# A change to a kernel

A Trainium2 kernel in raw Bass. Each change is traced through the code before it is run; then its result is given, and at the end why.

## The inputs

From the reference program:

~~~python
kernel_name = 'mk_perceiver_d1_seqx_r4_5c6122'
~~~

The reference program's inputs, by name, type and shape:

~~~text
x: float32 [8, 64, 256]
ctx_1024: float32 [8, 1601, 256]
L0_xattn_Wq: float32 [256, 256]
L0_xattn_bq: float32 [256]
L0_xattn_Wk: float32 [256, 256]
L0_xattn_bk: float32 [256]
L0_xattn_Wv: float32 [256, 256]
L0_xattn_bv: float32 [256]
L0_xattn_Wo: float32 [256, 256]
L0_xattn_bo: float32 [256]
L0_attn_key: float32 [4, 512, 256]
L0_attn_value: float32 [4, 512, 256]
L0_attn_in_proj_weight: float32 [768, 256]
L0_attn_out_proj_weight: float32 [256, 256]
L0_ffn_Wg: float32 [256, 8]
L0_ffn_bg: float32 [8]
L0_ffn_W1: float32 [8, 256, 1024]
L0_ffn_b1: float32 [8, 1024]
L0_ffn_W2: float32 [8, 1024, 256]
L0_ffn_b2: float32 [8, 256]
~~~

## The kernel

This version passes the check below. Parts that the changes do not touch are left out, as marked.

~~~python
from contextlib import ExitStack
import concourse.bass as bass
from concourse import mybir
F32 = mybir.dt.float32
F32R = mybir.dt.float32r
BF16 = mybir.dt.bfloat16
ACT = mybir.ActivationFunctionType
ALU = mybir.AluOpType
AX = mybir.AxisListType
P = 128
B, Q, D = 8, 64, 256
S = 1601
H, DK = 16, 16
DC = D // P
HG = P // DK
G = H // HG
PAIRS = HG // 2
TOK = B * Q
TT = TOK // P
KT = -(-S // P)
ROWS = [min(P, S - P * k) for k in range(KT)]
CW = 402
CH = [0, 400, 800, S - CW]
NC = len(CH)
EDGE = [0] + [c + CW for c in CH]
# ... lines 26 to 29 left out
STACK = len(Q_STACK) * DK
E, HID = 8, 1024
HC = HID // P
EPS = 1e-5
SCALE = 0.25
FAR = -1e30
# ... lines 36 to 41 left out
PIECES = 4
PIECE = DC * HID // PIECES
# ... lines 44 to 53 left out
FIRST_SPLIT = {0: [(0, 0), (0, 1)], 1: [(0, 2)], 2: [(0, 3)], 6: [(1, 0)], 8: [(1, 1)], 9: [(1, 2)]}
FIRST_STEPS = 12
LOAD_AT = [1, 3, 9, 12]
SHIFT_AT = KT - 1
# ... lines 58 to 64 stand in the diff
    def __init__(self, before, batch_after, chain, own=True):
        self.before = before
        self.at = {}
        self.ahead = {}
        order = []
        for s in range(STEPS):
            bi, k = divmod(s, KT)
            self.ahead[s], row = step_units(k, own, batch_after > bi, CHAIN_AT.get(s, []) if chain else [])
            self.at[s] = []
            for kind, u in row:
                self.at[s].append((len(order), kind, u))
# ... lines 76 to 82 left out
    def wait_filled(self, eng, sem, n):
        eng.wait_ge(sem, self.before[0] + n + 1)
    def wait_read_act(self, eng, by_act, kind):
        n = next(n for s in range(STEPS) for n, k, _ in self.at[s] if k == kind)
        eng.wait_ge(by_act, self.before[1] + self.counts(n + 1)[1])
    def wait_read_before(self, eng, by_act, s):
        n = sum(len(self.at[j]) for j in range(s))
        eng.wait_ge(by_act, self.before[1] + self.counts(n)[1])
    def wait_free(self, eng, by_act, by_dve, n):
        if n < RING:
            if n == 0 and not (isinstance(self.before[1], int) and self.before[1] == 0):
                eng.wait_ge(by_act, self.before[1])
                eng.wait_ge(by_dve, self.before[2])
            return
        a, d = self.counts(n - RING + 1)[1:]
        if self.by_act[n - RING]:
            eng.wait_ge(by_act, self.before[1] + a)
        else:
            eng.wait_ge(by_dve, self.before[2] + d)
# ... lines 102 to 116 left out
def add(a, b, times=1):
    return tuple(x + times * y for x, y in zip(a, b))
def runs():
# ... lines 120 to 126 left out
        prologue.at[s] = [(len(order) + i, *r) for i, r in enumerate(row)]
        order += [kind for kind, _ in row]
    prologue.by_act = [k in READ_BY_ACT for k in order]
    first = Units(prologue.total(), 2, False)
# ... lines 131 to 134 left out
    last = Units(add(start, middle_total, TT - 2), 1, True)
    tail = Units(add(last.before, last.total()), 0, True, False)
    return prologue, first, middle, last, tail
PROLOGUE, FIRST, MIDDLE, LAST, TAIL = runs()
def perceiver_kernel(nc, x, ctx_t, w_t, wg_t, biases, bo_row, bg_row, w1, b1, w2, b2, eye, masks, causal, out):
    stack = ExitStack()
    with stack:
        def sem(name):
            return stack.enter_context(nc.semaphore(name))
        def sb(name, shape, dt=F32, where=stack):
            return where.enter_context(nc.sbuf_tensor(name, shape, dt))
# ... lines 146 to 149 left out
        zero = sb("zero", [P, 1])
# ... lines 151 to 158 left out
        b1_sb = sb("b1_sb", [P, E, HC])
        b2_sb = sb("b2_sb", [E, D])
        x_all = sb("x_all", [P, TT, D])
        xn2_hi = sb("xn2_hi", [P, DC, TOK], F32R)
        xn2_lo = sb("xn2_lo", [P, DC, TOK], F32R)
# ... lines 164 to 196 left out
        with attn:
            wk_hi = sb("wk_hi", [P, DC, D], F32R, attn)
            wk_lo = sb("wk_lo", [P, DC, D], F32R, attn)
            wv_hi = sb("wv_hi", [P, DC, D], F32R, attn)
# ... lines 201 to 208 left out
            probs = sb("probs", [P, 2, G * 512], F32, attn)
            prob_sum = sb("prob_sum", [P, G * 512], F32, attn)
# ... lines 211 to 216 left out
            with pro:
                w_raw = sb("w_raw", [P, 2, DC, D], F32, pro)
                xn_all = sb("xn_all", [P, TT, D], F32, pro)
                xn_all_t = sb("xn_all_t", [P, DC, TOK], F32, pro)
                q_rest = sb("q_rest", [P, B, G, Q], F32, pro)
                q_mid = sb("q_mid", [P, B, G, Q], BF16, pro)
                q_lo = sb("q_lo", [P, B, G, Q], BF16, pro)
            SHARED = -(-5 * TOK * G * 4 // (S * 2))
# ... lines 225 to 236 stand in the diff
            i = c * 2 // NC
            lo = HALVES[i][0]
            return k_parts[i][:, part, g, EDGE[c] - lo:EDGE[c + 1] - lo]
        q_dram = nc.dram_tensor("q_dram", (STACK, HG, B, G * Q), BF16, kind="Internal").ap()
# ... lines 241 to 270 left out
        read_act = sem("read_act")
# ... lines 272 to 278 left out
        scores_done = sem("scores_done")
        exp_done = sem("exp_done")
        pv_done = sem("pv_done")
        summed = sem("summed")
        denom_done = sem("denom_done")
# ... lines 284 to 293 left out
        tile_done = sem("tile_done")
        w_in = [sem(f"w_in{i}") for i in range(2)]
        w_hi_done = sem("w_hi_done")
        w_split = sem("w_split")
        h_psum = sem("h_psum")
        h_ready = sem("h_ready")
        h_split = sem("h_split")
        y_chunk = sem("y_chunk")
# ... lines 302 to 309 stand in the diff
            def load(b, c):
                if not (is_first(b) and c < 2):
                    sp.wait_ge(ctx_lo_done, b * NC + c - 1)
                sp.dma_start(ctx_raw[:, c % 2, :, 0:EDGE[c + 1] - EDGE[c]],
                             ctx_t[b, :, :, EDGE[c]:EDGE[c + 1]]).then_inc(ctx_in[c % 2], 16)
            def save_keys(b, i):
                sp.wait_ge(k_lo_done, b * K_UNITS + (i + 1) * K_UNITS // 2)
                if not is_first(b):
                    sp.wait_ge(k_stacked[i], b * 16 * len(K_STACK))
                for part in range(PARTS):
                    sp.dma_start(k_dram[i][part].rearrange("i h g k -> h i (g k)"),
                                 k_parts[i][:, part].rearrange("p g k -> p (g k)")).then_inc(k_saved[i], 16)
            def stack_keys(b, i):
                sp.wait_ge(k_saved[i], (b + 1) * 16 * PARTS)
                rows = k_dram[i].rearrange("r i h g k -> (r i) (h g) k")
                lo, hi = HALVES[i]
                at = 0
                for first, last in K_STACK:
# ... lines 328 to 333 stand in the diff
            sp.dma_start(w_raw[:, :, :, :], w_t[:, 6:8]).then_inc(kv_weights_in, 16)
            sp.dma_start(ident[:, :], eye).then_inc(consts_in, 16)
            load(0, 0)
            sp.dma_start(bias_sb[:, :, :], biases).then_inc(consts_in, 16)
            load(0, 1)
            for dst, src in ((bo_sb[:, :], bo_row), (bg_sb[:, :], bg_row), (wg_sb[:, :, :], wg_t),
                             (b1_sb[:, :, :], b1), (b2_sb[:, :], b2), (causal_sb[:, :], causal)):
                sp.dma_start(dst, src).then_inc(late_in, 16)
            load(0, 2)
            load(0, 3)
            sp.wait_ge(q_split, 1)
            for r, part in enumerate(Q_STACK):
                sp.dma_start(q_dram[r * DK:(r + 1) * DK].rearrange("i h b q -> h i (b q)"),
                             (q_hi, q_mid, q_lo)[part][:, :, :, :].rearrange("p b g q -> p (b g q)")).then_inc(q_saved, 16)
            sp.wait_ge(q_saved, 16 * len(Q_STACK))
# ... lines 349 to 356 left out
            def tile(t, more):
                for s in range(STEPS):
                    bi, k = divmod(s, KT)
                    b = 2 * t + bi
                    if k == 0:
                        if not is_first(b):
                            sp.wait_ge(scores_done, b * KT)
# ... lines 364 to 369 stand in the diff
                        save_keys(b + 1, 1)
                    elif k == 7 and more > bi:
                        sp.wait_ge(scores_done, b * KT + -(-HALVES[0][1] // P))
                        stack_keys(b + 1, 0)
                    if k in LOAD_AT and more == 2:
                        load(b + 2, LOAD_AT.index(k))
            tile(0, 2)
            with sp.Fori(1, TT - 1) as t:
# ... lines 378 to 392 stand in the diff
        def _(pool):
            nc.gpsimd.memset(zero[:, :], 0.0).then_inc(consts_made, 1)
            nc.gpsimd.memset(neg_half[:, :], -0.5).then_inc(exponent_made, 1)
            nc.gpsimd.memset(ones_bf[:, :], 1.0).then_inc(consts_made, 1)
# ... lines 397 to 401 left out
            def inverse_root(n, width=1):
                pool.wait_ge(stats_ready, n)
                nc.gpsimd.tensor_tensor(rstd[:, 0:width], var_eps[:, 0:width], neg_half[:, 0:width],
# ... lines 405 to 420 left out
            pool.wait_ge(kv_weights_split, 2)
            pool.wait_ge(q_saved, 16 * len(Q_STACK))
            nc.gpsimd.memset(k_stack[STACK:STACK + 1, 0:SHARED, :], 1.0).then_inc(ones_row, 1)
            def tile(t, more, chain):
# ... lines 425 to 441 stand in the diff
                        inverse_root(2 * t)
                    if chain and "y2" in CHAIN_AT.get(s, []):
                        inverse_root(2 * t + 1)
            tile(0, 2, False)
            with pool.Fori(1, TT - 1) as t:
                tile(t, 2, True)
            tile(TT - 1, 1, True)
            inverse_root(2 * TT)
            inverse_root(2 * TT + 1)
        @block.scalar
        def _(act):
            def split_hi(b, c):
                act.wait_ge(ctx_in[c % 2], 16 * (2 * b + c // 2 + 1))
                nc.scalar.activation(ctx_hi[:, :, EDGE[c]:EDGE[c + 1]], ctx_raw[:, c % 2, :, 0:EDGE[c + 1] - EDGE[c]],
                                     ACT.Copy).then_inc(ctx_hi_done, 1)
            def middle_parts(units, s, b):
                for n, kind, u in units.at[s]:
                    if kind == "K":
                        c, g = divmod(u, G)
                        act.wait_ge(read_dve, units.before[2] + units.counts(n + 1)[2])
                        nc.scalar.activation(key_part(1, c, g), k_rest[:, u % 2, 0:EDGE[c + 1] - EDGE[c]],
                                             ACT.Copy).then_inc(k_mid_done, 1)
            def unit(units, n, kind, u, t, b, parity):
# ... lines 465 to 468 left out
                if kind == "K":
# ... lines 470 to 472 left out
                    nc.scalar.activation(key_part(0, c, g), src[:, EDGE[c] - CH[c]:CW],
                                         ACT.Identity, bias=bias_sb[:, 1, g:g + 1]).then_inc(k_hi_done, 1)
                elif kind in ("V", "VL"):
                    nc.scalar.activation(v_sb[0:ROWS[u], u * D:u * D + D], src[0:ROWS[u], 0:D],
                                         ACT.Copy).then_inc(read_act, 1)
                elif kind == "X":
                    nc.scalar.activation(q_stack[STACK:STACK + 1, parity, :, u, :],
                                         src[STACK:STACK + 1, :].rearrange("p (h q) -> p h q", h=HG),
                                         ACT.Copy).then_inc(read_act, 1)
                elif kind == "xt1":
                    nc.scalar.activation(xn_t[:, :, :].rearrange("p c n -> p (c n)"), src[:, 0:D],
                                         ACT.Copy).then_inc(read_act, 1)
# ... lines 485 to 489 left out
                elif kind == "v":
                    nc.scalar.activation(v2[:, :], src[:, 0:D], ACT.Copy).then_inc(read_act, 1)
# ... lines 492 to 496 left out
                elif kind == "xt2":
                    nc.scalar.activation(xn_t[:, :, :].rearrange("p c n -> p (c n)"), src[:, 0:D],
                                         ACT.Copy).then_inc(read_act, 1)
# ... lines 500 to 506 left out
                elif kind == "gt":
                    nc.scalar.activation(gates_t[:, :], src[0:E, 0:P], ACT.Copy).then_inc(read_act, 1)
# ... lines 509 to 524 left out
            nc.scalar.activation(xn_all_t[:, :, :], bank[:, 0:DC, :], ACT.Copy).then_inc(xt_ready, 1)
            prepare(0)
            act.wait_ge(q_psum, 1)
            for g in range(G):
                nc.scalar.activation(q_hi[:, :, g, :], bank[:, 2 + g, :].rearrange("p (b q) -> p b q", b=B),
                                     ACT.Identity, bias=bias_sb[:, 0, g:g + 1]).then_inc(q_hi_done, 1)
            act.wait_ge(q_rest_done, G)
# ... lines 532 to 537 stand in the diff
                    b = 2 * t + bi
                    n = b * KT + k
                    act.wait_ge(scores_done, n + 1)
                    if not (is_first(b) and k < 2):
                        act.wait_ge(pv_done, n - 1)
                        act.wait_ge(summed, n - 1)
                    nc.scalar.activation(probs[0:ROWS[k], s % 2, :].rearrange("p (g n) -> p g n", g=G),
# ... lines 545 to 550 stand in the diff
            with act.Fori(1, TT - 1) as t:
# ... lines 552 to 583 stand in the diff
                experts(p, True)
            experts(E // 2 - 1, False)
        @block.vector
        def _(dve):
            links = [0, 0]
            def link(ins):
                links[0] += 1
                ins.then_inc(dve_step, 1)
                dve.wait_ge(dve_step, links[1] + links[0])
            def statistics(src, at=0):
                link(nc.vector.bn_stats(stats[:, at, :], src))
# ... lines 595 to 600 left out
            def split_lo(b, c):
                dve.wait_ge(ctx_hi_done, b * NC + c + 1)
                nc.vector.tensor_tensor(ctx_lo[:, :, EDGE[c]:EDGE[c + 1]], ctx_raw[:, c % 2, :, 0:EDGE[c + 1] - EDGE[c]],
                                        ctx_hi[:, :, EDGE[c]:EDGE[c + 1]].bitcast(F32),
                                        ALU.subtract).then_inc(ctx_lo_done, 1)
            def finish_heads(src, dst, done, freed=None):
                both = src.rearrange("p (w s q) -> p w s q", w=2 * G, s=2)
                link(nc.vector.tensor_scalar(odd[:, :, :], both[:, :, 1, :], mask_sb[:, HG + 1:HG + 2], None, ALU.mult))
                ins = nc.vector.scalar_tensor_tensor(out=own[:, :, :], in0=both[:, :, 0, :], scalar=mask_sb[:, HG:HG + 1],
# ... lines 610 to 612 left out
                else:
                    ins.then_inc(read_dve, 1)
# ... lines 615 to 617 left out
            def on_diagonal(dst, values, done):
                nc.vector.tensor_tensor(dst, ident[:, :].unsqueeze(1).broadcast_to([P, G * PAIRS, P]),
                                        values.unsqueeze(2).broadcast_to([P, G * PAIRS, P]), ALU.mult).then_inc(done, 1)
# ... lines 621 to 688 left out
            def chain_between(units, s, t):
                if "y1" in CHAIN_AT.get(s - 1, []):
                    normalize(xn[:, :], x1[:, :], 2 * t + 2, xn1_ready)
                if "y2" in CHAIN_AT.get(s - 1, []):
                    normalize(xn[:, :], x1[:, :], 2 * t + 3, xn2_ready)
                for bi, after in ((0, "qk"), (1, "st01")):
                    if after in CHAIN_AT.get(s - 1, []):
                        units.wait_read_act(dve, read_act, after)
                        spread_own_queries(bi)
                if "router" in CHAIN_AT.get(s - 1, []):
                    route(units, t)
# ... lines 700 to 704 left out
            for w, hi, lo in ((0, wk_hi, wk_lo), (1, wv_hi, wv_lo)):
                link(nc.vector.tensor_copy(hi[:, :, :], w_raw[:, w]))
                nc.vector.tensor_tensor(lo[:, :, :], w_raw[:, w], hi[:, :, :].bitcast(F32),
                                        ALU.subtract).then_inc(kv_weights_split, 1)
# ... lines 709 to 712 left out
            def low_parts(units, s, b):
                for _, kind, u in units.at[s]:
                    if kind == "K":
                        c, g = divmod(u, G)
                        dve.wait_ge(k_mid_done, b * K_UNITS + u + 1)
                        nc.vector.tensor_tensor(key_part(2, c, g), k_rest[:, u % 2, 0:EDGE[c + 1] - EDGE[c]],
                                                key_part(1, c, g), ALU.subtract).then_inc(k_lo_done, 1)
# ... lines 720 to 732 left out
            for g in range(G):
                dve.wait_ge(q_hi_done, g + 1)
                nc.vector.scalar_tensor_tensor(
                    out=q_rest[:, :, g, :], in0=bank[:, 2 + g, :].rearrange("p (b q) -> p b q", b=B),
                    scalar=bias_sb[:, 0, g:g + 1], in1=q_hi[:, :, g, :], op0=ALU.add,
                    op1=ALU.subtract).then_inc(q_rest_done, 1)
            dve.wait_ge(q_mid_done, 1)
            nc.vector.tensor_tensor(q_lo[:, :, :, :], q_rest[:, :, :, :], q_mid[:, :, :, :], ALU.subtract)\
# ... lines 741 to 743 left out
            dve.wait_ge(late_in, LATE_DMAS * 16)
            nc.vector.tensor_copy(causal_bf[:, :], causal_sb[:, :])
            link(nc.vector.memset(earlier[:, :, :], 0.0))
            for e in range(1, E):
# ... lines 748 to 757 stand in the diff
                        finish_heads(bank[:, O, :], o_t[:, :, at:at + Q], o_ready)
                    if k == SHIFT_AT - 1 and more > bi:
                        n = max(n for j in range(s) for n, kind, _ in units.at[j] if kind == "M")
                        dve.wait_ge(read_dve, units.before[2] + units.counts(n + 1)[2])
                        find_shift()
                    for m, kind, u in units.at[s]:
                        unit(units, m, kind, u, t - 1, b + 1, (bi + 1) % 2)
                    low_parts(units, s, b + 1)
                    if chain:
# ... lines 767 to 772 stand in the diff
                links[0] = start
                links[1] = (t - 1) * TILE_LINKS
                tile(t, MIDDLE(t), 2, True)
            assert links[0] == start + TILE_LINKS, links[0] - start
            links[:] = [start + (TT - 2) * TILE_LINKS, 0]
# ... lines 778 to 817 stand in the diff
            with dve.Fori(1, E // 2 - 1) as p:
                links[0] = start
                links[1] = (p - 1) * per
# ... lines 821 to 828 stand in the diff
                n = 0
                for (a_hi, a_lo), (b_hi, b_lo) in pairs:
                    for lhs, rhs in ((a_hi, b_hi), (a_hi, b_lo), (a_lo, b_hi)):
                        n += 1
                        last = nc.tensor.matmul(dst, lhs, rhs, start=(start and n == 1),
                                                stop=(stop and n == 3 * len(pairs)), **more)
                return last
            def weigh_heads(dst_bank, at, lhs, p_rows, start, stop):
                for g in range(G):
                    for j in range(PAIRS):
                        ins = nc.tensor.matmul(dst_bank[32 * j:32 * j + 32, (at + g) * P:(at + g + 1) * P], lhs(g, j),
# ... lines 840 to 842 left out
            def transposes(dst):
                for c in range(DC):
                    ins = nc.tensor.transpose(dst[:, c * P:c * P + P], xn[:, c * P:c * P + P], ident[:, :])
                return ins
            def unit(units, n, kind, u, t, b, parity):
                dst = bank[:, UNIT + n % RING, :]
                units.wait_free(pe, read_act, read_dve, n)
                if kind == "K":
                    c, g = divmod(u, G)
                    pe.wait_ge(ctx_lo_done, b * NC + c + 1)
                    cols, keys = slice(g * P, g * P + P), slice(CH[c], CH[c] + CW)
                    ins = split_product(dst[:, 0:CW], [((wk_hi[:, d, cols], wk_lo[:, d, cols]),
                                                        (ctx_hi[:, d, keys], ctx_lo[:, d, keys])) for d in range(DC)])
                elif kind == "X":
                    if u == 0:
                        pe.wait_ge(shift_ready, b + 1)
                    ins = nc.tensor.matmul(dst[STACK:P, :], ones_bf[:, 0:P - STACK],
                                           shift[:, u * PAIRS:(u + 1) * PAIRS].rearrange("p j c -> p (j c)"),
                                           start=True, stop=True)
                elif kind in ("V", "VL"):
# ... lines 863 to 866 left out
                    ins = split_product(dst[0:ROWS[u], 0:D], [((ctx_hi[:, d, keys], ctx_lo[:, d, keys]),
                                                               (wv_hi[:, d, :], wv_lo[:, d, :])) for d in range(DC)])
                elif kind == "M":
# ... lines 870 to 874 left out
                    ins = nc.tensor.matmul(dst[:, 0:EDGE[c + 1] - EDGE[c]],
                                           qbd[:, g, 2 * j:2 * j + 2, :].rearrange("p s q -> p (s q)"),
                                           key_part(0, c, g), start=True, stop=True)
                elif kind == "y1":
# ... lines 879 to 881 left out
                    ins = nc.tensor.matmul(dst[:, 0:D], ones_f[0:1, :], bo_all[:, :], start=False, stop=True)
                elif kind == "xt1":
                    pe.wait_ge(xn1_ready, t + 1)
                    ins = transposes(dst)
                elif kind == "qk":
                    units.wait_read_act(pe, read_act, "xt1")
                    for w in range(2):
                        for g in range(G):
                            for c in range(DC):
                                ins = nc.tensor.matmul(dst[:, (w * G + g) * P:(w * G + g + 1) * P],
                                                       w_sb[:, 2 + w, c, g * P:g * P + P], xn_t[:, c, :],
                                                       start=(c == 0), stop=(c == DC - 1))
                elif kind == "v":
                    for c in range(DC):
                        ins = nc.tensor.matmul(dst[:, 0:D], xn_t[:, c, :], w_sb[:, 4, c, :], start=(c == 0),
                                               stop=(c == DC - 1))
                elif kind in ("s0", "s1"):
# ... lines 899 to 901 left out
                    for g in range(G):
                        for j in range(PAIRS):
                            m = g * PAIRS + j
                            ins = nc.tensor.matmul(dst[:, m * Q:m * Q + Q],
                                                   qbd2[:, g, 2 * j:2 * j + 2, :].rearrange("p s q -> p (s q)"),
                                                   k2_t[:, g, bi * Q:bi * Q + Q], start=True, stop=True)
                elif kind.startswith("st"):
                    bi, g = int(kind[2]), int(kind[3])
                    pe.wait_ge(shift2_ready, 2 * t + bi + 1)
                    half = dst[bi * Q:bi * Q + Q, :]
# ... lines 912 to 916 left out
                    ins = nc.tensor.matmul(half, causal_bf[:, :], ident_bf[:, :].unsqueeze(1).broadcast_to([P, PAIRS, P]),
                                           start=False, stop=True)
                elif kind in ("o0", "o1"):
# ... lines 920 to 925 left out
                    ins = weigh_heads(dst, G, lambda g, j: ones_f[rows, 0:32], probs2[rows, :], False, True)
                elif kind == "y2":
                    pe.wait_ge(o2_ready, 2 * (t + 1))
                    for g in range(G):
                        ins = nc.tensor.matmul(dst[:, 0:D], o2_t[:, g, :], w_sb[:, 5, g, :], start=(g == 0),
                                               stop=(g == G - 1))
                elif kind == "xt2":
                    pe.wait_ge(xn2_ready, t + 1)
                    ins = transposes(dst)
                elif kind == "router":
# ... lines 936 to 938 left out
                    ins = nc.tensor.matmul(dst[:, 0:E], ones_f[0:1, :], bg_sb[:, :], start=False, stop=True)
                elif kind == "gt":
                    pe.wait_ge(gates_ready, t + 1)
                    ins = nc.tensor.transpose(dst[0:E, 0:P], gate_tile[:, :], ident[:, :])
                elif kind == "b2":
                    units.wait_read_act(pe, read_act, "gt")
                    ins = nc.tensor.matmul(dst[:, 0:D], gates_t[:, :], b2_sb[:, :], start=True, stop=True)
                ins.then_inc(filled, 1)
            def scores(units, b, bi, k):
# ... lines 948 to 957 left out
                for g in range(G):
                    for h in range(HG):
                        ins = nc.tensor.matmul(bank[0:rows, 2 * buf + g, h * Q:h * Q + Q],
# ... lines 961 to 982 left out
            for t in range(TT):
                for c in range(DC):
                    ins = nc.tensor.transpose(bank[:, c, t * P:t * P + P], xn_all[:, t, c * P:c * P + P], ident[:, :])
            ins.then_inc(xt_psum, 1)
# ... lines 987 to 990 left out
            for g in range(G):
                for c in range(DC):
                    ins = nc.tensor.matmul(bank[:, 2 + g, :], w_sb[:, 0, c, g * P:g * P + P], xn_all_t[:, c, :],
                                           start=(c == 0), stop=(c == DC - 1))
            ins.then_inc(q_psum, 1)
            for c in range(DC):
                ins = nc.tensor.matmul(bank[0:1, O, 0:D], bias_sb[:, 2, c:c + 1], w_sb[:, 1, c, :], start=(c == 0),
                                       stop=(c == DC - 1))
            ins.then_inc(bo_psum, 1)
            for k in range(1, FIRST_STEPS):
                prepare(k)
            def tile(t, units):
                for s in range(STEPS):
# ... lines 1004 to 1015 left out
                    if k == 0 and not is_first(b):
                        weigh(b - 1, (bi + 1) % 2, KT - 1)
                    if k >= 2:
                        weigh(b, bi, k - 1)
                    for n, kind, u in units.at[s]:
                        if kind in AFTER_WEIGHING:
                            unit(units, n, kind, u, t - 1, b + 1, (bi + 1) % 2)
            pe.wait_ge(ones_row, 2)
            pe.wait_ge(late_in, LATE_DMAS * 16)
            tile(0, FIRST)
            with pe.Fori(1, TT - 1) as t:
                tile(t, MIDDLE(t))
# ... lines 1028 to 1074 stand in the diff
    from concourse.bass_utils import run_bass_kernel_spmd
    def t(w):
        w = np.asarray(w)
        return w.T.reshape(DC, P, -1).transpose(1, 0, 2)
    f = {k: np.asarray(v) for k, v in a.items()}
    wi = f["L0_attn_in_proj_weight"]
    ctx = f["ctx_1024"].transpose(0, 2, 1).reshape(B, DC, P, S).transpose(0, 2, 1, 3)
    weights = np.stack([t(f["L0_xattn_Wq"]), t(f["L0_xattn_Wo"]), t(wi[0:D]), t(wi[D:2 * D]), t(wi[2 * D:3 * D]),
                        t(f["L0_attn_out_proj_weight"]), t(f["L0_xattn_Wk"]), t(f["L0_xattn_Wv"])], 1)
    biases = np.stack([f["L0_xattn_" + n].reshape(DC, P).T for n in ("bq", "bk", "bv")], 1)
# ... lines 1085 to 1087 left out
    hidden = np.where(np.arange(Q)[None] > (row % Q)[:, None], np.float32(FAR), np.float32(0))
# ... lines 1089 to 1108 left out
~~~

## The check

Each version is built for the chip and then run in the instruction-level simulator with its race detector on. The run must end, and the outputs must be finite and agree with the reference within bounds. A version can fail by a data race, a semaphore race, a deadlock, NaN or inf, wrong values, a read of memory that it has not written, or a refusal by the build. The simulator fills memory that was never written with NaN and refuses most reads of bytes that still belong to an earlier tile.

## Change 1, to the kernel above

~~~diff
--- before.py
+++ after.py
@@ -58,7 +58,9 @@
 LAST_V_AT = 1
 CHAIN_AT = {3: ["y1"], 5: ["xt1"], 6: ["qk", "v"], 8: ["s0"], 10: ["st00", "st01"], 12: ["s1"], 14: ["st10", "st11"],
             15: ["o0"], 16: ["o1"], 18: ["y2"], 20: ["xt2"], 21: ["router"], 23: ["gt"], 24: ["b2"]}
-SPLIT_W_AT = [10, 12, 14, 15, 16, 18, 20, 21]
+SPLIT_W_AT = [2, 3, 4, 5, 6, 7, 8, 9]
+FIRST_EXPERT_AT = [5, 6, 8, 10, 12, 14, 16, 18]
+HALF = TT // 2
 AFTER_WEIGHING = {"V", "VL"}
 READ_BY_ACT = {"v", "V", "VL", "X", "xt1", "qk", "st00", "st01", "st10", "st11", "xt2", "router", "gt"}
 class Units:
@@ -225,12 +227,15 @@
             k_stack = sb("k_stack", [STACK + 1, HG * G, S], BF16, attn)
         moe = ExitStack()
         with moe:
-            raw_sb = [sb(f"raw_sb{i}", [P, 2, DC * HID], F32, moe) for i in range(2)]
-            w_hi = [sb(f"w_hi{i}", [P, 2, DC * HID], F32R, moe) for i in range(2)]
-            w_lo = [sb(f"w_lo{i}", [P, 2, DC * HID], F32R, moe) for i in range(2)]
+            raw_0 = sb("raw_0", [P, 2, DC * HID], F32, moe)
+            w_hi_0 = sb("w_hi_0", [P, 2, DC * HID], F32R, moe)
+            w_lo_0 = sb("w_lo_0", [P, 2, DC * HID], F32R, moe)
             h_raw = sb("h_raw", [P, 2, TOK], F32, moe)
             h_hi = sb("h_hi", [P, 4, TOK], F32R, moe)
             h_lo = sb("h_lo", [P, 4, TOK], F32R, moe)
+            raw_sb = [raw_0, sb("raw_1", [P, 2, DC * HID], F32, moe)]
+            w_hi = [w_hi_0, sb("w_hi_1", [P, 2, DC * HID], F32R, moe)]
+            w_lo = [w_lo_0, sb("w_lo_1", [P, 2, DC * HID], F32R, moe)]
         bank = stack.enter_context(nc.psum_tensor("bank", [P, 8, 512], F32))
         UNIT, O = 4, 7
         def key_part(part, c, g):
@@ -302,8 +307,22 @@
         y_taken = sem("y_taken")
         stored = sem("stored")
         block = stack.enter_context(nc.Block())
+        def chunk_of_all(e, c):
+            return (e + 1) * HC + c
         def is_first(b):
             return isinstance(b, int) and b == 0
+        def sum_probabilities(engine, eng, b, k, s):
+            n = b * KT + k
+            eng.wait_ge(exp_done, n + 1)
+            if k == 0:
+                if not is_first(b):
+                    eng.wait_ge(denom_done, b)
+                acc = zero[:, 0:1].broadcast_to([P, G * 512])
+            else:
+                eng.wait_ge(summed, n)
+                acc = prob_sum[0:ROWS[k], :]
+            engine.tensor_tensor(prob_sum[0:ROWS[k], :], probs[0:ROWS[k], s % 2, :], acc[0:ROWS[k]],
+                                 ALU.add).then_inc(summed, 1)
         @block.sync
         def _(sp):
             sp.dma_start(x_all[:, :, :], x).then_inc(x_in, 16)
@@ -328,6 +347,9 @@
                     sp.dma_start(k_stack[at:at + (last - first) * DK, :, lo:hi],
                                  rows[first * DK:last * DK]).then_inc(k_stacked[i], 16)
                     at += (last - first) * DK
+            def load_expert(e, i):
+                sp.dma_start(raw_sb[i][:, 0], w1[e]).then_inc(w_in[i], 16)
+                sp.dma_start(raw_sb[i][:, 1], w2[e]).then_inc(w_in[i], 16)
             def stack_queries(b, parity):
                 sp.dma_start(q_stack[0:STACK, parity].rearrange("p h g q -> p h (g q)"),
                              q_dram[:, :, bass.ds(b, 1), :].rearrange("p h b q -> p h (b q)")).then_inc(q_stacked, 16)
@@ -364,6 +386,9 @@
                         stack_keys(b, 1)
                         if more > bi:
                             stack_queries(b + 1, (bi + 1) % 2)
+                        if more == bi == 1:
+                            sp.wait_ge(scores_done, b * KT + 1)
+                            load_expert(0, 0)
                     elif k == 2 and more > bi:
                         save_keys(b + 1, 0)
                     elif k == 5 and more > bi:
@@ -378,15 +403,12 @@
                 tile(t, 2)
             tile(TT - 1, 1)
             sp.wait_ge(denom_done, B)
-            for e in range(2):
-                sp.dma_start(raw_sb[e][:, 0], w1[e]).then_inc(w_in[e], 16)
-                sp.dma_start(raw_sb[e][:, 1], w2[e]).then_inc(w_in[e], 16)
+            load_expert(1, 1)
             with sp.Fori(1, E // 2) as p:
                 for i in range(2):
                     sp.wait_ge(w_split, (2 * p + i - 1) * 2 * PIECES)
-                    sp.dma_start(raw_sb[i][:, 0], w1[2 * p + i]).then_inc(w_in[i], 16)
-                    sp.dma_start(raw_sb[i][:, 1], w2[2 * p + i]).then_inc(w_in[i], 16)
-            sp.wait_ge(y_taken, E)
+                    load_expert(2 * p + i, i)
+            sp.wait_ge(y_taken, E + 1)
             sp.dma_start(out, x_all[:, :, :]).then_inc(stored, 16)
             sp.wait_ge(stored, 16)
         @block.gpsimd
@@ -425,17 +447,8 @@
                 for s in range(STEPS):
                     bi, k = divmod(s, KT)
                     b = 2 * t + bi
-                    n = b * KT + k
-                    pool.wait_ge(exp_done, n + 1)
-                    if k == 0:
-                        if not is_first(b):
-                            pool.wait_ge(denom_done, b)
-                        acc = zero[:, 0:1].broadcast_to([P, G * 512])
-                    else:
-                        pool.wait_ge(summed, n)
-                        acc = prob_sum[0:ROWS[k], :]
-                    nc.gpsimd.tensor_tensor(prob_sum[0:ROWS[k], :], probs[0:ROWS[k], s % 2, :], acc[0:ROWS[k]],
-                                            ALU.add).then_inc(summed, 1)
+                    if not more == bi == 1:
+                        sum_probabilities(nc.gpsimd, pool, b, k, s)
                     if k == 0 and more > bi:
                         spread_queries(b + 1)
                     if chain and "y1" in CHAIN_AT.get(s, []):
@@ -532,6 +545,19 @@
             nc.scalar.activation(q_mid[:, :, :, :], q_rest[:, :, :, :], ACT.Copy).then_inc(q_mid_done, 1)
             for k in range(1, FIRST_STEPS):
                 prepare(k)
+            def split_w(i, count, j):
+                w, part = divmod(j, PIECES)
+                if j == 0:
+                    act.wait_ge(w_in[i], count)
+                at = slice(part * PIECE, part * PIECE + PIECE)
+                nc.scalar.activation(w_hi[i][:, w, at], raw_sb[i][:, w, at], ACT.Copy).then_inc(w_hi_done, 1)
+            def gelu(e, c, n, width, wait):
+                act.wait_ge(h_psum, n + 1)
+                if wait:
+                    act.wait_ge(h_split, n - 1)
+                nc.scalar.activation(h_raw[:, c % 2, 0:width], bank[:, c % 4 if width == TOK else c % 2, 0:width],
+                                     ACT.Gelu, bias=b1_sb[:, bass.ds(e, 1), c:c + 1].rearrange("p a b -> p (a b)"))\
+                    .then_inc(h_ready, 1)
             def tile(t, units, more):
                 for s in range(STEPS):
                     bi, k = divmod(s, KT)
@@ -545,6 +571,8 @@
                                          bank[0:ROWS[k], 2 * (s % 2):2 * (s % 2) + 2, :], ACT.Exp,
                                          scale=SCALE).then_inc(exp_done, 1)
                     step(units, s, t - 1, b + 1, (bi + 1) % 2)
+                    if more == bi == 1 and k in SPLIT_W_AT:
+                        split_w(0, 32, SPLIT_W_AT.index(k))
                     if k in SPLIT_AT and (more == 2 or more > bi and SPLIT_AT[k][0] == 1):
                         split_hi(b + SPLIT_AT[k][0], SPLIT_AT[k][1])
             tile(0, FIRST, 2)
@@ -552,32 +580,20 @@
                 tile(t, MIDDLE(t), 2)
             tile(TT - 1, LAST, 1)
             act.wait_ge(late_in, LATE_DMAS * 16)
-            def split_w(i, count, j):
-                w, part = divmod(j, PIECES)
-                if j == 0:
-                    act.wait_ge(w_in[i], count)
-                at = slice(part * PIECE, part * PIECE + PIECE)
-                nc.scalar.activation(w_hi[i][:, w, at], raw_sb[i][:, w, at], ACT.Copy).then_inc(w_hi_done, 1)
             for s in range(STEPS):
-                if s in SPLIT_W_AT:
-                    act.wait_ge(denom_done, B)
-                    split_w(0, 32, SPLIT_W_AT.index(s))
                 for m, kind, u in TAIL.at[s]:
                     unit(TAIL, m, kind, u, TT - 1, B, 0)
+                if s in FIRST_EXPERT_AT:
+                    c = FIRST_EXPERT_AT.index(s)
+                    gelu(0, c, c, HALF * P, c >= 2)
             def experts(p, more):
                 for i in range(2):
                     e = 2 * p + i
                     for c in range(HC):
-                        n = e * HC + c
-                        act.wait_ge(h_psum, n + 1)
-                        if not (is_first(p) and i == 0 and c < 2):
-                            act.wait_ge(h_split, n - 1)
-                        nc.scalar.activation(h_raw[:, c % 2, :], bank[:, c % 4, :], ACT.Gelu,
-                                             bias=b1_sb[:, bass.ds(e, 1), c:c + 1].rearrange("p a b -> p (a b)"))\
-                            .then_inc(h_ready, 1)
+                        gelu(e, c, chunk_of_all(e, c), HALF * P if is_first(p) and i == 0 else TOK, True)
                         if i == 0 or more:
                             if c == PIECES and not (is_first(p) and i == 0):
-                                act.wait_ge(y_chunk, e * HC)
+                                act.wait_ge(y_chunk, chunk_of_all(e, 0))
                             split_w((i + 1) % 2, 32 * (p + 1 + i), c)
             experts(0, True)
             with act.Fori(1, E // 2 - 1) as p:
@@ -748,10 +764,18 @@
                 nc.vector.memset(earlier[:, e, 0:e], 1.0)
             dve.wait_ge(bo_psum, 1)
             link(nc.vector.tensor_tensor(bo_all[:, :], bank[0:1, O, 0:D], bo_sb[:, :], ALU.add))
+            def split_w(i, n, j):
+                w, part = divmod(j, PIECES)
+                at = slice(part * PIECE, part * PIECE + PIECE)
+                dve.wait_ge(w_hi_done, n + 1)
+                nc.vector.tensor_tensor(w_lo[i][:, w, at], raw_sb[i][:, w, at], w_hi[i][:, w, at].bitcast(F32),
+                                        ALU.subtract).then_inc(w_split, 1)
             def tile(t, units, more, chain):
                 for s in range(STEPS):
                     bi, k = divmod(s, KT)
                     b = 2 * t + bi
+                    if more == bi == 1:
+                        sum_probabilities(nc.vector, dve, b, k, s)
                     if k == 1 and not is_first(b):
                         dve.wait_ge(denom_done, b)
                         at = (bi + 1) % 2 * Q
@@ -767,6 +791,8 @@
                         chain_between(units, s, t - 1)
                     if k in SPLIT_AT and (more == 2 or more > bi and SPLIT_AT[k][0] == 1):
                         split_lo(b + SPLIT_AT[k][0], SPLIT_AT[k][1])
+                    if more == bi == 1 and k in SPLIT_W_AT:
+                        split_w(0, SPLIT_W_AT.index(k), SPLIT_W_AT.index(k))
             tile(0, FIRST, 2, False)
             start = links[0]
             with dve.Fori(1, TT - 1) as t:
@@ -778,40 +804,40 @@
             tile(TT - 1, LAST, 1, True)
             dve.wait_ge(denom_done, B)
             finish_heads(bank[:, O, :], o_t[:, :, Q:2 * Q], o_ready)
-            def split_w(i, n, j):
-                w, part = divmod(j, PIECES)
-                at = slice(part * PIECE, part * PIECE + PIECE)
-                dve.wait_ge(w_hi_done, n + 1)
-                nc.vector.tensor_tensor(w_lo[i][:, w, at], raw_sb[i][:, w, at], w_hi[i][:, w, at].bitcast(F32),
-                                        ALU.subtract).then_inc(w_split, 1)
-            def gated_sum(e, i):
-                for t in range(TT):
+            def gated_sum(e, first, last, at):
+                for t in range(first, last):
                     ins = nc.vector.scalar_tensor_tensor(
-                        out=x_all[:, t, :], in0=bank[:, 4 + 2 * i + t // 2, (t % 2) * D:(t % 2) * D + D],
+                        out=x_all[:, t, :], in0=bank[:, at + t // 2, (t % 2) * D:(t % 2) * D + D],
                         scalar=gates[:, t, bass.ds(e, 1)], in1=x_all[:, t, :], op0=ALU.mult, op1=ALU.add)
                 ins.then_inc(y_taken, 1)
+            def split_h(c, n, width, wait):
+                dve.wait_ge(h_ready, n + 1)
+                if wait:
+                    dve.wait_ge(y_chunk, n - 3)
+                link(nc.vector.tensor_copy(h_hi[:, c % 4, 0:width], h_raw[:, c % 2, 0:width]))
+                nc.vector.tensor_tensor(h_lo[:, c % 4, 0:width], h_raw[:, c % 2, 0:width],
+                                        h_hi[:, c % 4, 0:width].bitcast(F32), ALU.subtract).then_inc(h_split, 1)
             for s in range(STEPS):
-                if s in SPLIT_W_AT:
-                    split_w(0, SPLIT_W_AT.index(s), SPLIT_W_AT.index(s))
-                chain_between(TAIL, s, TT - 1)
                 for m, kind, u in TAIL.at[s]:
                     unit(TAIL, m, kind, u, TT - 1, B, 0)
+                chain_between(TAIL, s, TT - 1)
+                if s in FIRST_EXPERT_AT:
+                    c = FIRST_EXPERT_AT.index(s)
+                    split_h(c, c, HALF * P, c >= 4)
+                elif s == FIRST_EXPERT_AT[-1] + 3:
+                    dve.wait_ge(y_chunk, HC)
+                    gated_sum(0, 0, HALF, 3)
             def experts(p, more):
                 for i in range(2):
                     e = 2 * p + i
+                    half = is_first(p) and i == 0
                     for c in range(HC):
-                        n = e * HC + c
-                        dve.wait_ge(h_ready, n + 1)
-                        if not (is_first(p) and i == 0 and c < 4):
-                            dve.wait_ge(y_chunk, n - 3)
-                        link(nc.vector.tensor_copy(h_hi[:, c % 4, :], h_raw[:, c % 2, :]))
-                        nc.vector.tensor_tensor(h_lo[:, c % 4, :], h_raw[:, c % 2, :], h_hi[:, c % 4, :].bitcast(F32),
-                                                ALU.subtract).then_inc(h_split, 1)
+                        split_h(c, chunk_of_all(e, c), HALF * P if half else TOK, True)
                         if i == 0 or more:
                             split_w((i + 1) % 2, (e + 1) * 2 * PIECES + c, c)
-                        if c == 2 and not (is_first(p) and i == 0):
-                            dve.wait_ge(y_chunk, e * HC)
-                            gated_sum(e - 1, (i + 1) % 2)
+                        if c == 2 and not half:
+                            dve.wait_ge(y_chunk, chunk_of_all(e, 0))
+                            gated_sum(e - 1, HALF if is_first(p) else 0, TT, 4 + 2 * ((i + 1) % 2))
             experts(0, True)
             start = links[0]
             per = 2 * HC
@@ -821,8 +847,8 @@
                 experts(p, True)
             links[:] = [start + (E // 2 - 2) * per, 0]
             experts(E // 2 - 1, False)
-            dve.wait_ge(y_chunk, E * HC)
-            gated_sum(E - 1, 1)
+            dve.wait_ge(y_chunk, chunk_of_all(E, 0))
+            gated_sum(E - 1, 0, TT, 6)
         @block.tensor
         def _(pe):
             def split_product(dst, pairs, start=True, stop=True, **more):
@@ -1028,47 +1054,63 @@
             tile(TT - 1, LAST)
             weigh(B - 1, 1, KT - 1)
             denominators(B - 1)
+            def hidden(i, c, n, at, first, last):
+                w = [w_hi[i][:, 0, :].rearrange("p (d n) -> p d n", d=DC), w_lo[i][:, 0, :].rearrange("p (d n) -> p d n", d=DC)]
+                cols, toks = slice(c * P, c * P + P), slice(first * P, last * P)
+                split_product(bank[:, at, 0:(last - first) * P],
+                              [((w[0][:, d, cols], w[1][:, d, cols]), (xn2_hi[:, d, toks], xn2_lo[:, d, toks]))
+                               for d in range(DC)]).then_inc(h_psum, 1)
+            def output(i, c, n, at, first, last):
+                pe.wait_ge(h_split, n + 1)
+                cols = slice(c * D, c * D + D)
+                for t in range(first, last):
+                    toks = slice((t - first) * P, (t - first) * P + P)
+                    ins = split_product(bank[:, at + t // 2, (t % 2) * D:(t % 2) * D + D],
+                                        [((h_hi[:, c % 4, toks], h_lo[:, c % 4, toks]), (w_hi[i][:, 1, cols], w_lo[i][:, 1, cols]))],
+                                        start=(c == 0 and t % 2 == 0), stop=(c == HC - 1), skip_group_check=True)
+                ins.then_inc(y_chunk, 1)
+            pe.wait_ge(w_split, 2 * PIECES)
+            pe.wait_ge(tile_done, HALF)
             for s in range(STEPS):
                 for n, kind, u in TAIL.at[s]:
                     unit(TAIL, n, kind, u, TT - 1, B, 0)
-            def hidden(e, i, c):
-                n = e * HC + c
-                if not (isinstance(e, int) and e == 0 and c < 4):
-                    pe.wait_ge(h_ready, n - 3)
-                w = [w_hi[i][:, 0, :].rearrange("p (d n) -> p d n", d=DC), w_lo[i][:, 0, :].rearrange("p (d n) -> p d n", d=DC)]
-                cols = slice(c * P, c * P + P)
-                split_product(bank[:, c % 4, :], [((w[0][:, d, cols], w[1][:, d, cols]), (xn2_hi[:, d, :], xn2_lo[:, d, :]))
-                                                  for d in range(DC)]).then_inc(h_psum, 1)
-            def output(n, i, c):
-                pe.wait_ge(h_split, n + 1)
-                cols = slice(c * D, c * D + D)
-                for t in range(TT):
-                    toks = slice(t * P, t * P + P)
-                    ins = split_product(bank[:, 4 + 2 * i + t // 2, (t % 2) * D:(t % 2) * D + D],
-                                        [((h_hi[:, c % 4, toks], h_lo[:, c % 4, toks]), (w_hi[i][:, 1, cols], w_lo[i][:, 1, cols]))],
-                                        start=(c == 0 and t % 2 == 0), stop=(c == HC - 1), skip_group_check=True)
-                ins.then_inc(y_chunk, 1)
+                if s in FIRST_EXPERT_AT:
+                    c = FIRST_EXPERT_AT.index(s)
+                    if c >= 2:
+                        pe.wait_ge(h_ready, c - 1)
+                    hidden(0, c, c, c % 2, 0, HALF)
+                    if c > 0:
+                        output(0, c - 1, c - 1, 3, 0, HALF)
+                elif s == FIRST_EXPERT_AT[-1] + 1:
+                    output(0, HC - 1, HC - 1, 3, 0, HALF)
             pe.wait_ge(tile_done, TT)
+            pe.wait_ge(h_ready, HC)
+            pe.wait_ge(y_taken, 1)
             def experts(p):
                 for i in range(2):
                     e = 2 * p + i
+                    half = is_first(p) and i == 0
                     for c in range(HC):
-                        if c == 0:
+                        n = chunk_of_all(e, c)
+                        if c == 0 and not half:
                             pe.wait_ge(w_split, e * 2 * PIECES + PIECES)
-                        hidden(e, i, c)
+                        if not half or c >= 2:
+                            pe.wait_ge(h_ready, n - 1 if half else n - 3)
+                        hidden(i, c, n, c % 2 if half else c % 4, HALF if half else 0, TT)
                         if c >= 2:
-                            if c == 2:
+                            if c == 2 and not half:
                                 pe.wait_ge(w_split, e * 2 * PIECES + 2 * PIECES)
-                            if c == 2 and not (is_first(p)):
-                                pe.wait_ge(y_taken, e - 1)
-                            output(e * HC + c - 2, i, c - 2)
-                        elif not (is_first(p) and i == 0):
-                            output(e * HC + c - 2, (i + 1) % 2, HC + c - 2)
+                            if c == 2 and not is_first(p):
+                                pe.wait_ge(y_taken, e)
+                            output(i, c - 2, n - 2, 4 + 2 * i, HALF if half else 0, TT)
+                        elif not half:
+                            output((i + 1) % 2, HC + c - 2, n - 2, 4 + 2 * ((i + 1) % 2),
+                                   HALF if is_first(p) else 0, TT)
             experts(0)
             with pe.Fori(1, E // 2) as p:
                 experts(p)
             for c in (HC - 2, HC - 1):
-                output((E - 1) * HC + c, 1, c)
+                output(1, c, chunk_of_all(E - 1, c), 6, 0, TT)
 def kernel(**a):
     import numpy as np
     import concourse.bacc as bacc
~~~

### Trace

1. Hunks in order.
- Constants: `SPLIT_W_AT` becomes steps 2..9 of the last batch. New `FIRST_EXPERT_AT` and `HALF` = 2.
- Allocation: `raw_0`, `w_hi_0`, `w_lo_0` move to the front of the `moe` stack, and slot 1 moves behind `h_lo`.
- Helpers: `chunk_of_all`, and `sum_probabilities` (`exp_done`, `denom_done`, `summed`, `prob_sum`).
- sync: `load_expert`. Expert 0 is loaded in batch 7 at k = 0 behind `scores_done`; expert 1 keeps `denom_done`. The final wait is `y_taken` E + 1.
- gpsimd: batch 7's sums are dropped.
- scalar: `split_w` in batch 7, `gelu` in the tail, and expert counts shifted by HC.
- vector: batch 7's sums, `split_w`, `split_h`, a ranged `gated_sum`, and the tail's unit/chain order swapped.
- tensor: `hidden`/`output` take bank and tile ranges. Half of expert 0 runs in the tail (banks 0, 1, 3), the other half in `experts(0)`.

2. Which old bytes lie under the new front tensors? `attn` and `moe` are successive stacks at the same level, so by the printed nesting they begin at the same address. `attn` starts with `wk_hi`, `wk_lo`, `wv_hi`, each [P, 2, 256] of 4 bytes = 2048 B. `raw_0` is 2·2·1024·4 = 16384 B. Its first half, `raw_sb[0][:, 0]`, is 8192 B, so it covers all three named tensors (bytes 0..6143). Lines 201-208 are left out, but `wv_lo` must be near by. The three front tensors together cover 49152 B of the old region, while batch 7 of attention is still running. Every late reader in that range needs an order.

3. When is the DMA issued? `if more == bi == 1` holds in `tile(TT - 1, 1)` at bi = 1, so b = 7. It sits in the k == 0 branch: `sp.wait_ge(scores_done, b * KT + 1)` waits for 7·13 + 1 = 92, the scores of key tile 0 of batch 7. Then `sp.dma_start(raw_sb[i][:, 0], w1[e])` writes. Earlier waits on that queue (`scores_done` 91, the `k_saved` of `stack_keys(7, 1)`) concern keys and earlier scores only.

4. Who still reads `wk_*`? K units of batch 7 are made during batch 6 under `more > bi`. Their keys are saved and stacked before batch 7's scores need them, and `k_saved` depends on `k_lo_done`, which follows those products. This part is ordered.

5. Who still reads `wv_*`? The V and VL units run `split_product(dst[0:ROWS[u], 0:D], [((ctx_hi[:, d, keys], ctx_lo[:, d, keys]), (wv_hi[:, d, :], wv_lo[:, d, :])) ...])`. Is any of them later than score 91? Three facts bear on it.
- `FIRST_STEPS = 12` against KT = 13, together with the `own=True` argument and the separate kind "VL", points to one V tile of a batch being left for that batch's own steps.
- `LAST_V_AT = 1` names its step, k = 1.
- Of the runs whose building is printed, `tail` is the only run with `own` False, and it has no own batches.
The body of `step_units` is left out, so the placement is read from these names and arguments.

6. The order on TensorE for b = 7: at k = 0 it weighs `weigh(b - 1, ..., KT - 1)`, tile 12 of batch 6. Only after that can `v_sb` tile 12 be overwritten, which confirms that batch 7's tile 12 cannot be made in batch 6's steps. "VL" is in `AFTER_WEIGHING`, so it is issued after the weighing of its step. Lines 1004-1015 are left out, but the lag is visible: at step k `weigh(b, bi, k - 1)` follows, ACT waits `scores_done` n + 1 at step n, and one `weigh(B - 1, 1, KT - 1)` remains after the tile. So scores of tile 0 precede VL on the queue. `scores_done` = 92 then says nothing of VL's completion, nor of its start.

7. Could another wait close it? VL's completion is told by `filled`, and ACT's copy of it by `read_act`. The sync queue waits on neither before `load_expert(0, 0)`. ACT's `split_w` comes later (k = 2), after its VL copy at step 1, so `w_hi_0` and `w_lo_0` are ordered behind VL; only the raw load is not. The Trainium skill's SBUF page says DMA and engine ports are physically separate, so no port arbitration holds the write back. The DMA write of `raw_0` and TensorE's read of `wv_hi` touch the same bytes with no order between them.

8. Sums moved to VectorE: batch 7 at k = 0 waits `exp_done` 92 and `denom_done` 7. Later steps wait `summed` n. Pool's last sum is n = 90, giving `summed` = 91, and VectorE continues from it. ACT's exp at n waits `summed` n - 1, so no cycle forms. The old `prob_sum` reader is covered by `denom_done`. Operands are SBUF fp32, legal.

9. Tail on TensorE: `w_split` ≥ 8 comes from the eight pieces of batch 7, and `tile_done` ≥ 2 from tiles 0 and 1. `hidden(0, c)` for c = 0 goes to bank 0 and c = 1 to bank 1. For c = 2, `h_ready` ≥ 1 frees bank 0; for c = 7, ≥ 6 frees bank 1. Output tiles 0 and 1 fill the two halves of bank 3, and units use the ring from bank 4. Width is 256 columns of fp32, within one bank. `start` clears the bank's bits at t = 0 only, and t = 1 finds them clear, the pattern the PSUM page allows for two groups in one bank.

10. Counts after the tail: `h_psum`, `h_ready`, `h_split` and `y_chunk` stand at 8 each. `chunk_of_all(0, 0)` = 8 continues them. The second half of expert 0 at c = 0 uses bank 0 after `h_ready` 8, and its output goes to bank 4 + 1 = 5 after `h_split` ≥ 9, which VectorE gives only once its tail is done. For e = 1, c = 2, `y_chunk` ≥ 24 precedes `gated_sum(0, 2, 4, 4)`, whose base + t//2 is bank 5: agrees. Expert 1 outputs to 6 and 7. At e = 2, `y_taken` ≥ 2 means the second part of expert 0 is taken. The last `y_taken` is 9 = E + 1.

11. The swap of unit and `chain_between` in VectorE's tail: s0 is at 8 and the spread after qk at 7; s1 is at 12 and the spread after st01 at 11. y2 at 18 is normalised at 19, before xt2 at 20. No producer falls behind its consumer, so no deadlock appears.

12. Weighing: the split counts, banks and tail order hold. The raw load is the weak place. It is issued after score tile 0 of batch 7, while the last V product of that batch at k = 1 still reads `wv_hi` under the same bytes. The race detector should report this before any wrong value is compared. The reservation is the unprinted `step_units`. The forecast is a data race.

Verdict before the run: it fails with a data race (chance of passing: 22 in 100).

### Result

The version failed with a data race.

~~~text
RaceCondition: Single-core race (core 0)
READ(wv_hi) without proper synchronization with prior op WRITE(raw_0) that updates w_in0 to 16, but this READ only waited on w_in0 >= 0. The prior op is SDMA packets on HWDGE queue of SP (qSPDynamicHW) engines 0,1,2,3,4,5,6,7,8,9,10,11,12,13,14,15 (#152 on engine 0).
Prior Instruction I-342 :  SP DMACopy wait:S[scores_done]>=92 out=[dt.float32@raw_0_set:[[4096, 128], [1, 2048]]] in=[dt.float32@in_w1_set:[[2048, 128], [1, 2048]]] queue=qSPDynamicHW mode=Copy oob_is_err=True cce_op=AluOpType.bypass single_packet=False ant_dge_precooked=True  update:S[w_in0]+=16
Current Instruction I-7996 :  PE Matmult wait:S[read_act]>=144 out=[dt.float32@bank_set+3072:[[4096, 65], [1, 256]]] in=[dt.float32r@wv_hi_set:[[512, 128], [1, 256]], dt.float32r@ctx_hi_set+1536:[[3202, 128], [1, 65]]] start_tensor_calc=True stop_tensor_calc=False tile_size=(128, 128) tile_position=(0, 0) 
~~~

## Trying a fix

Steps 5 to 7 found this fault: `I-342` writes `raw_0` after `scores_done` 92, while `I-7996`, the 65-row last V product, reads `wv_hi`. The load must wait for that product; `pv_done` 93, the weighing of tile 1, follows it in TensorE's printed order if `LAST_V_AT` places it.

~~~diff
--- before.py
+++ after.py
@@ -388,5 +388,5 @@
                             stack_queries(b + 1, (bi + 1) % 2)
                         if more == bi == 1:
-                            sp.wait_ge(scores_done, b * KT + 1)
+                            sp.wait_ge(pv_done, b * KT + 2)
                             load_expert(0, 0)
                     elif k == 2 and more > bi:
~~~

Step 1's V product precedes step 2's `weigh(b, bi, 1)` on TensorE, and `pv_done` 93 counts that weighing, as ScalarE's wait for n - 1 shows. ScalarE issues the exps of tiles 0 to 2 before its first `split_w` waits on the load, so no cycle is seen. The risk is a longer-lived attention tensor, declared in lines 201-208, under `w_hi_0` or `w_lo_0`, which the first race would have hidden. A pass is more likely than not. Chance of passing: 72 in 100.

The patched version failed with a data race.

~~~text
PsumBankConflict: PSUM bank conflict (core 0): PE WRITE(bank) and the earlier Activation READ(bank) both use PSUM bank 0, partitions 0-31, and nothing orders them: the earlier instruction is Activation instruction #465 and engine PE is only synchronized with Activation instructions through #463. Two engines may not access one 2048-byte PSUM bank within the same 32-partition quadrant at the same time, reads included and whether or not their bytes overlap (here partitions 0-127 on Activation and 0-127 on PE): the bank is one single-ported RAM per partition and the hardware does not arbitrate. On trn2 the NEFF runs to completion and NRT reports TRAINIUM_NC_ERROR_TYPE_PSUM_COLLISION (NRT_EXEC_COMPLETED_WITH_ERR, code 1004), a colliding read can return corrupted data and a colliding Activation or DVE write is mostly dropped; measured for every pairing of a PE write, an Activation read or write and a DVE read or write in one block, clean across quadrants and across banks. Order the two with a semaphore wait, or put them on different banks. (neuron-cc's scheduler fences such pairs, in a pas
~~~

### A second try, on top of the first

The run no longer shows the `wv_hi` race; a bank conflict that it hid now shows. The printed message is cut at its end. PE writes bank 0 while unordered against Activation read #465; PE knows Activation only through #463. The fitting place, by recount, is `experts(0)`. The second half of expert 0 puts chunk 14 in bank 0 and chunk 15 in bank 1 (`c % 2`). Expert 1's `hidden` for n = 16 takes bank 0 after `h_ready` n - 3 = 13. `output` of chunk 13 adds `h_split` 14, so ScalarE is known through chunk 13. Its queue alternates `gelu` and `split_w`, so chunk 14's read lies two instructions later. The change set this off with `n - 1 if half else n - 3`. Bank 1 has the same slip at n = 17. Both chunks need `h_ready` n - 1: 15 and 16.

~~~diff
--- before.py
+++ after.py
@@ -1096,5 +1096,5 @@
                             pe.wait_ge(w_split, e * 2 * PIECES + PIECES)
                         if not half or c >= 2:
-                            pe.wait_ge(h_ready, n - 1 if half else n - 3)
+                            pe.wait_ge(h_ready, n - 1 if half or is_first(p) and c < 2 else n - 3)
                         hidden(i, c, n, c % 2 if half else c % 4, HALF if half else 0, TT)
                         if c >= 2:
~~~

`h_ready` 15 and 16 cover the last reads of banks 0 and 1 before expert 1 writes them. Their gelus need `h_psum` up to 16 and `h_split` up to 14, all fed by work already queued, so no cycle arises. Banks 2 and 3 are free by then, and from c = 4 the distance of four holds again. A further fault hidden in later experts is possible, but the recount of `y_taken`, `y_chunk` and `w_split` found none. Chance of passing: 88 in 100.

The patched version passed the check.

The run confirms both added waits together; neither was passed alone, and a chip was not used. The patch cures both faults. `pv_done` 93 also waits for the weighing of tile 1, later than the V product's end, so the load is issued later than it must be but stays in batch 7. That the V product stands at step 1 was read from `LAST_V_AT`, with `step_units` left out. The second message names no chunk: its place was found by recount, and no message shows the slip in bank 1 by itself. The check reports no further fault.

## Why change 1 failed

The message's rule decides the first fault: accesses of two queues to the same bytes, one of them a write, need an order between them. `raw_0` stands first in `moe`, as `raw_sb0` did before; what is new is its early load. In the passing kernel `sp.wait_ge(denom_done, B)` stood before every expert load.

The second message gives the other rule: two engines may not be in one PSUM bank and quadrant without an order, whether or not their bytes overlap. A reuse wait has to count the bank's last reader. Before the change each chunk took bank `c % 4`, HC is a multiple of four, and n - 3 was therefore right across experts. With two banks in use the distance is two, also for the first chunks that follow.

On a chip expert weights could replace `wv_hi` during the product, since the skill's SBUF page gives DMA its own ports and nothing holds the write back. Harm is possible, not run.

The trace in hindsight. The forecast was right. Steps 2, 3, 6 and 7 decided it; the result bears out the doubtful placement in the unprinted `step_units`. Step 5's "only run with `own` False" holds of the printed runs alone: the left-out building of `prologue` gives it `own` False too.

Step 1: `raw_0` did not move to the front, since `raw_sb0` already stood first in `moe`; of the three, only `w_hi_0` and `w_lo_0` moved forward.

Step 6: "at step k `weigh(b, bi, k - 1)` follows" is printed only for `k >= 2`; where tile 0 is weighed is left out.

Step 10: "`y_chunk` ≥ 24" is false; `chunk_of_all(1, 0)` is 16.

Step 12: "banks ... hold" is false. The trace recounted the banks inside each half of expert 0 but not where expert 1 takes over. The first try's run showed this second fault, and the patched version, with the longer wait for expert 1's first two chunks, passed.

To carry over. When a buffer lies over earlier ones and its load is issued earlier, find the last reader or writer of every byte beneath it, and check that the DMA's wait covers that access, by its own completion or by that of work ordered after it. When two phases rotate banks differently, recount the reuse wait where they meet.
